# First hand-synchronised version of the whole perceiver layer: latent cross-attention, bank attention and the expert-choice feed-forward, on five engines with raw semaphores

A Trainium2 kernel in raw Bass, reviewed for correctness before it was run.

## The reference

~~~python
import numpy as np
import jax
import jax.numpy as jnp
def _softmax(x, axis=-1):
    return jax.nn.softmax(x, axis=axis)
def _gelu(x):
    return jax.nn.gelu(x, approximate=True)
def _silu(x):
    return jax.nn.silu(x)
def _sigmoid(x):
    return jax.nn.sigmoid(x)
def _layernorm(x, axis=-1, eps=1e-05):
    m = jnp.mean(x, axis=axis, keepdims=True)
    v = jnp.var(x, axis=axis, keepdims=True)
    return (x - m) / jnp.sqrt(v + eps)
def _scatter_add(tgt, idx, src, axis=0):
    return tgt.at[idx].add(src)
def _segment_sum(src, seg, n):
    return jax.ops.segment_sum(src, seg, n)
kernel_name = 'mk_perceiver_d1_seqx_r4_1cd5a0'
def setup_inputs(seed: int=0):
    np.random.seed(seed)
    _w = jnp.asarray
    def _rec_inputs():
        import jax
        import jax.numpy as jnp
        _rk = jax.random.key(seed)
        x = -0.0002928 + 1 * jax.random.normal(jax.random.fold_in(_rk, 1), (4, 64, 256), jnp.float32)
        _lenS = 64 - jax.random.randint(jax.random.fold_in(_rk, 7), (4,), 0, max(1, 64 // 4) + 1, jnp.int32)
        _lenS2 = 1024 - jax.random.randint(jax.random.fold_in(_rk, 8), (4,), 0, max(1, 1024 // 4) + 1, jnp.int32)
        _ctx_512P = jax.random.normal(jax.random.fold_in(_rk, 11), (4, 16, 128), jnp.float32)
        _ctx_512c = jax.random.dirichlet(jax.random.fold_in(_rk, 511), 0.3 * jnp.ones((16,), jnp.float32), (4, 1024))
        _ctx_512t = jnp.einsum('bsk,bkd->bsd', _ctx_512c, _ctx_512P)
        _ctx_512t = _ctx_512t * jax.lax.rsqrt(jnp.mean(jnp.square(_ctx_512t)) + 1e-12) * 0.953939
        ctx_512 = -1.52775e-05 + 0.999936 * (_ctx_512t + 0.3 * jax.random.normal(jax.random.fold_in(_rk, 611), (4, 1024, 128), jnp.float32))
        return (x, ctx_512)
    x, ctx_512 = _rec_inputs()
    def _L0_xattn_setup():
        import jax, jax.numpy as jnp
        import numpy as np
        NUM_HEADS = 16
        HEAD_DIM = 64
        Q_DIM = 256
        KV_DIM = 128
        INNER = NUM_HEADS * HEAD_DIM
        key = jax.random.key(seed)
        ks = jax.random.split(key, 7)
        B, N, M = (32, 128, 512)
        q = jax.random.normal(ks[0], (B, N, Q_DIM), dtype=jnp.float32)
        kv = jax.random.normal(ks[1], (B, M, KV_DIM), dtype=jnp.float32)
        Wq = jax.random.normal(ks[2], (Q_DIM, INNER), dtype=jnp.float32) / np.sqrt(Q_DIM)
        Wk = jax.random.normal(ks[3], (KV_DIM, INNER), dtype=jnp.float32) / np.sqrt(KV_DIM)
        Wv = jax.random.normal(ks[4], (KV_DIM, INNER), dtype=jnp.float32) / np.sqrt(KV_DIM)
        Wo = jax.random.normal(ks[5], (INNER, Q_DIM), dtype=jnp.float32) / np.sqrt(INNER)
        bo = jax.random.normal(ks[6], (Q_DIM,), dtype=jnp.float32) * 0.01
        return {'q': q, 'kv': kv, 'Wq': Wq, 'Wk': Wk, 'Wv': Wv, 'Wo': Wo, 'bo': bo}
    _L0_xattn_all = _L0_xattn_setup()
    _L0_xattn_in = {k: v for k, v in _L0_xattn_all.items() if k in ('Wq', 'Wk', 'Wv', 'Wo', 'bo')}
    del _L0_xattn_all
    def _L0_attn_setup():
        import jax, jax.numpy as jnp
        import numpy as np
        import math
        IN_FEATURES = 256
        OUT_FEATURES = 256
        N_BANK = 2048
        N_LAYER = 12
        N_EMBD = 256
        key = jax.random.key(seed)
        kq, kk, kv = jax.random.split(key, 3)
        q = jax.random.normal(kq, (4, 512, IN_FEATURES), dtype=jnp.float32)
        k = 0.02 * jax.random.normal(kk, (N_BANK, IN_FEATURES), dtype=jnp.float32)
        v_std = 2.0 / N_LAYER / math.sqrt(N_EMBD)
        v = v_std * jax.random.normal(kv, (N_BANK, OUT_FEATURES), dtype=jnp.float32)
        return {'q': q, 'k': k, 'v': v}
    _L0_attn_all = _L0_attn_setup()
    _L0_attn_in = {k: v for k, v in _L0_attn_all.items() if k in ('k', 'v')}
    del _L0_attn_all
    def _L0_ffn_setup():
        import jax, jax.numpy as jnp
        import numpy as np
        DIM = 256
        NUM_EXPERTS = 8
        HIDDEN = 1024
        CAP_FACTOR = 2.0
        B, S = (4, 512)
        key = jax.random.key(seed)
        ks = jax.random.split(key, 6)
        scale_r = 1.0 / np.sqrt(DIM)
        scale_1 = 1.0 / np.sqrt(DIM)
        scale_2 = 1.0 / np.sqrt(HIDDEN)
        return {'x': jax.random.normal(ks[0], (B, S, DIM), dtype=jnp.float32), 'router_w': jax.random.uniform(ks[1], (NUM_EXPERTS, DIM), jnp.float32, -scale_r, scale_r), 'w1': jax.random.uniform(ks[2], (NUM_EXPERTS, DIM, HIDDEN), jnp.float32, -scale_1, scale_1), 'b1': jax.random.uniform(ks[3], (NUM_EXPERTS, HIDDEN), jnp.float32, -scale_1, scale_1), 'w2': jax.random.uniform(ks[4], (NUM_EXPERTS, HIDDEN, DIM), jnp.float32, -scale_2, scale_2), 'b2': jax.random.uniform(ks[5], (NUM_EXPERTS, DIM), jnp.float32, -scale_2, scale_2)}
    _L0_ffn_all = _L0_ffn_setup()
    _L0_ffn_in = {k: v for k, v in _L0_ffn_all.items() if k in ('router_w', 'w1', 'b1', 'w2', 'b2')}
    del _L0_ffn_all
    return {'x': x, 'ctx_512': ctx_512, 'L0_xattn_Wq': _L0_xattn_in['Wq'], 'L0_xattn_Wk': _L0_xattn_in['Wk'], 'L0_xattn_Wv': _L0_xattn_in['Wv'], 'L0_xattn_Wo': _L0_xattn_in['Wo'], 'L0_xattn_bo': _L0_xattn_in['bo'], 'L0_attn_k': _L0_attn_in['k'], 'L0_attn_v': _L0_attn_in['v'], 'L0_ffn_router_w': _L0_ffn_in['router_w'], 'L0_ffn_w1': _L0_ffn_in['w1'], 'L0_ffn_b1': _L0_ffn_in['b1'], 'L0_ffn_w2': _L0_ffn_in['w2'], 'L0_ffn_b2': _L0_ffn_in['b2']}
def reference(x, ctx_512, L0_xattn_Wq, L0_xattn_Wk, L0_xattn_Wv, L0_xattn_Wo, L0_xattn_bo, L0_attn_k, L0_attn_v, L0_ffn_router_w, L0_ffn_w1, L0_ffn_b1, L0_ffn_w2, L0_ffn_b2):
    import jax
    import jax.numpy as jnp
    def _L0_xattn_ref(q, kv, Wq, Wk, Wv, Wo, bo):
        import jax, jax.numpy as jnp
        import numpy as np
        NUM_HEADS = 16
        HEAD_DIM = 64
        Q_DIM = 256
        KV_DIM = 128
        INNER = NUM_HEADS * HEAD_DIM
        B, N, _ = q.shape
        M = kv.shape[1]
        scale = HEAD_DIM ** (-0.5)
        qh = (q @ Wq).reshape(B, N, NUM_HEADS, HEAD_DIM).transpose(0, 2, 1, 3)
        kh = (kv @ Wk).reshape(B, M, NUM_HEADS, HEAD_DIM).transpose(0, 2, 1, 3)
        vh = (kv @ Wv).reshape(B, M, NUM_HEADS, HEAD_DIM).transpose(0, 2, 1, 3)
        scores = jnp.einsum('bhnd,bhmd->bhnm', qh, kh) * scale
        attn = jax.nn.softmax(scores, axis=-1)
        out = jnp.einsum('bhnm,bhmd->bhnd', attn, vh)
        out = out.transpose(0, 2, 1, 3).reshape(B, N, INNER)
        return out @ Wo + bo
    def _L0_attn_ref(q, k, v):
        import jax, jax.numpy as jnp
        import numpy as np
        import math
        IN_FEATURES = 256
        OUT_FEATURES = 256
        N_BANK = 2048
        N_LAYER = 12
        N_EMBD = 256
        scores = jnp.einsum('btd,nd->btn', q, k)
        sqrt_n = jnp.sqrt(jnp.asarray(scores.shape[-1], scores.dtype))
        norm = jnp.linalg.norm(scores, axis=-1, keepdims=True)
        gated = jax.nn.gelu(scores / norm * sqrt_n, approximate=False)
        return jnp.einsum('btn,no->bto', gated, v)
    def _L0_ffn_ref(x, router_w, w1, b1, w2, b2):
        import jax, jax.numpy as jnp
        import numpy as np
        DIM = 256
        NUM_EXPERTS = 8
        HIDDEN = 1024
        CAP_FACTOR = 2.0
        B, S = (4, 512)
        Bz, Sz, Dz = x.shape
        E = router_w.shape[0]
        capacity = max(1, int(Sz * CAP_FACTOR / E) + 1)
        scores = jax.nn.softmax(jnp.einsum('bsd,ed->bse', x, router_w), axis=-1)
        scores_t = jnp.swapaxes(scores, 1, 2)
        gate_vals, sel_idx = jax.lax.top_k(scores_t, capacity)
        b_idx = jnp.arange(Bz)[:, None, None]
        tokens = x[b_idx, sel_idx]
        h = jnp.einsum('becd,edh->bech', tokens, w1) + b1[None, :, None, :]
        h = jax.nn.gelu(h, approximate=False)
        y = jnp.einsum('bech,ehd->becd', h, w2) + b2[None, :, None, :]
        gated = y * gate_vals[..., None]
        out = jnp.zeros_like(x).at[b_idx, sel_idx].add(gated)
        return out
    x = x + _L0_xattn_ref(_layernorm(x, axis=-1), ctx_512, L0_xattn_Wq, L0_xattn_Wk, L0_xattn_Wv, L0_xattn_Wo, L0_xattn_bo)
    x = x + _L0_attn_ref(_layernorm(x, axis=-1), L0_attn_k, L0_attn_v)
    x = x + _L0_ffn_ref(_layernorm(x, axis=-1), L0_ffn_router_w, L0_ffn_w1, L0_ffn_b1, L0_ffn_w2, L0_ffn_b2)
    return x
_drawn_inputs = setup_inputs
def setup_inputs(seed=0):
    import zlib
    import numpy as np
    out = dict(_drawn_inputs(seed))
    spreads = {}
    factors = {'L0_xattn_bo': 6.072, 'L0_ffn_b1': 8.0, 'L0_ffn_b2': 8.0}
    for name, (base, spread) in spreads.items():
        noise = np.random.default_rng([zlib.crc32(name.encode()), seed]).standard_normal(out[name].shape)
        drawn = base * np.exp(spread * noise) if base else spread * noise
        out[name] = jnp.asarray(drawn.astype(out[name].dtype))
    for name, factor in factors.items():
        out[name] = (out[name] * factor).astype(out[name].dtype)
    return out
~~~

## The kernel

A first version; none has passed the check yet.

The kernel runs the three residual sublayers in one block. It folds Wk into the queries, so scores come straight from the context, and applies Wv only after attention has averaged the context. Score tiles pass through a software pipeline: PE computes scores and transposes, DVE takes maxima, ACT exponentiates, and the two halves of each transposed pair are evacuated by ACT and DVE. Setup for the next sublayer (bank-key transposes, first-half projection, second LayerNorm) fills pipeline slack. Experts stream through a four-deep weight ring, three of its slots placed in regions that earlier phases have vacated.

~~~python
from contextlib import ExitStack
import concourse.bass as bass
from concourse import mybir
F32 = mybir.dt.float32
I32 = mybir.dt.int32
ALU = mybir.AluOpType
ACT = mybir.ActivationFunctionType
AX = mybir.AxisListType
P = 128
BANK = 512
EPS = 1e-5
def perceiver_kernel(nc, x, ctx_in, wq, wk, wv, wo, bo, bank_k, bank_v, router_w, w1, b1, w2, b2, out):
    B, SEQ, D = x.shape
    KEYS, CD = ctx_in.shape[1:]
    INNER = wq.shape[1]
    HD = 64
    H = INNER // HD
    NBANK = bank_k.shape[0]
    E, _, HID = w1.shape
    CAP = int(SEQ * 2.0 / E) + 1
    TOK = B * SEQ
    NJ = TOK // P
    DC = D // P
    KC = KEYS // P
    MC = INNER // P
    NB = NBANK // P
    HC = HID // P
    TPB = H * SEQ // P
    TILES = B * TPB
    GT = 4
    GROUPS = TILES // GT
    SLOTS = 2 * CAP
    AS = NJ * SLOTS
    RING = 4
    with ExitStack() as stack:
        def sb(name, shape, dt=F32):
            return stack.enter_context(nc.sbuf_tensor(name, shape, dt))
        def sem(name):
            return stack.enter_context(nc.semaphore(name))
        x_sb = sb("x_sb", [P, NJ, D])
        xn = sb("xn", [P, NJ, D])
        x1 = sb("x1", [P, NJ, D])
        x2 = sb("x2", [P, NJ, D])
        xT = sb("xT", [P, DC, TOK])
        bo_bc = sb("bo_bc", [P, D])
        region_a = sb("region_a", [P, 4096])
        wk_sb = sb("wk_sb", [P, INNER])
        wkT = sb("wkT", [P, MC, CD])
        wv_sb = sb("wv_sb", [P, INNER])
        wo_sb = sb("wo_sb", [P, MC, D])
        region_q = sb("region_q", [P, 4096])
        region_c = sb("region_c", [P, 4096])
        ctxT = sb("ctxT", [P, 2, KEYS])
        region_p = sb("region_p", [P, 3 * KEYS])
        region_t = sb("region_t", [P, 8192])
        rb = sb("rb", [P, BANK])
        aT = sb("aT", [P, MC, P])
        region_0 = sb("region_0", [P, 4096])
        region_1 = sb("region_1", [P, 4096])
        region_k = sb("region_k", [P, 4096])
        v_sb = sb("v_sb", [P, NB, D])
        ident = sb("ident", [P, P])
        rw_sb = sb("rw_sb", [E, D])
        rwT = sb("rwT", [P, DC, E])
        b1_sb = sb("b1_sb", [E * HC, P])
        b1T = sb("b1T", [P, E * HC])
        earlier = sb("earlier", [P, P])
        later = sb("later", [P, P])
        slot_no = sb("slot_no", [P, NJ, AS])
        count17 = sb("count17", [P, CAP], I32)
        bn6 = sb("bn6", [P, NJ, 6])
        mv = sb("mv", [P, NJ, 2])
        vare = sb("vare", [P, NJ])
        rstd = sb("rstd", [P, NJ])
        mhalf = sb("mhalf", [P, 1])
        nmax = sb("nmax", [P, TILES])
        den = sb("den", [P, TILES])
        rden = sb("rden", [P, TILES])
        ssq = sb("ssq", [P, NJ])
        msq = sb("msq", [P, NJ])
        rnorm = sb("rnorm", [P, NJ])
        lmax = sb("lmax", [P, NJ])
        lexp = sb("lexp", [P, NJ, E])
        lsum = sb("lsum", [P, NJ])
        lrec = sb("lrec", [P, NJ])
        prob = sb("prob", [P, NJ, E])
        rank_ge = sb("rank_ge", [P, NJ, E])
        rank_gt = sb("rank_gt", [P, NJ, E])
        rank = sb("rank", [P, NJ, E])
        cmp_junk = sb("cmp_junk", [P, 2, P])
        wq_sb = region_a[:, 0:2048].rearrange("p (c n) -> p c n", c=DC)
        qhT = region_a[:, 2048:4096].rearrange("p (m t) -> p m t", m=MC)
        oT = region_a[:, :].rearrange("p (h t) -> p h t", h=H)
        qt = region_q[:, :].rearrange("p (b h s) -> p b h s", b=B, h=H)
        ctx_sb = region_c[:, :].rearrange("p (b c d) -> p b c d", b=B, c=KC)
        probs = region_p[:, :].rearrange("p (n k) -> p n k", n=3)
        b2_bc = region_p[0:AS, 0:E * D].rearrange("p (e d) -> p e d", e=E)
        pT = region_t[:, :].rearrange("p (n c q) -> p n c q", n=2, c=KC)
        act_bank = region_t[:, 0:4096].rearrange("p (j n) -> p j n", j=NJ)
        actT = region_t[:, 4096:8192].rearrange("p (j i t) -> p j i t", j=NJ, i=NB)
        k_sb = region_1[:, :].rearrange("p (i d) -> p i d", i=NB)
        kT = region_k[:, :].rearrange("p (c n) -> p c n", c=DC)
        rings = [region_0, region_1, region_c, region_q]
        w1_sb = [r[:, 0:2048].rearrange("p (c n) -> p c n", c=DC) for r in rings]
        w2_sb = [r[:, 2048:4096].rearrange("p (m d) -> p m d", m=HC) for r in rings]
        at = 0
        def carve(n):
            nonlocal at
            at += n
            return region_k[:, at - n:at]
        own = carve(NJ * E * SLOTS).rearrange("p (j e s) -> p j e s", j=NJ, e=E)
        xgT = carve(DC * E * AS).rearrange("p (c e s) -> p c e s", c=DC, e=E)
        gated = carve(2 * NJ * AS).rearrange("p (n j s) -> p n j s", n=2, j=NJ)
        gatedT = carve(2 * TOK)[0:AS, :].rearrange("p (n t) -> p n t", n=2)
        y_sb = region_t[0:AS, 0:2 * D].rearrange("p (n d) -> p n d", n=2)
        h_in = region_t[:, 1024:1024 + 2 * HC * AS].rearrange("p (n m s) -> p n m s", n=2, m=HC)
        h_act = region_t[:, 4096:4096 + 2 * HC * AS].rearrange("p (n m s) -> p n m s", n=2, m=HC)
        fin = region_t[:, 6144:6144 + NJ * D].rearrange("p (j d) -> p j d", j=NJ)
        ps = stack.enter_context(nc.psum_tensor("ps", [P, 2, 4 * BANK], F32))
        def bank(r, n, width=BANK):
            return ps[:, r, n * BANK:n * BANK + width]
        def score_ps(g):
            return ps[:, 0, (g % 2) * KEYS:(g % 2 + 1) * KEYS]
        TURN0, TURN1, PV, MISC = range(4)
        x_in, wk_in, wq_in, wv_in, wo_in, bo_in = (sem(f"{n}_in") for n in ("x", "wk", "wq", "wv", "wo", "bo"))
        ctx_ld = [sem(f"ctx{b}_in") for b in range(B)]
        rw_in, b1_in, b2_in, k_in, v_in = (sem(f"{n}_in") for n in ("rw", "b1", "b2", "k", "v"))
        w1_in = [sem(f"w1_slot{n}_in") for n in range(RING)]
        w2_in = [sem(f"w2_slot{n}_in") for n in range(RING)]
        out_done = sem("out_done")
        pool_step = sem("pool_step")
        consts = sem("consts")
        resid = sem("resid")
        var_ok = sem("var_ok")
        rstd_ok = sem("rstd_ok")
        normed = sem("normed")
        turned = sem("turned")
        turn_act = sem("turn_act")
        turn_dve = sem("turn_dve")
        q_ps = sem("q_ps")
        q_act = sem("q_act")
        q_dve = sem("q_dve")
        scored = sem("scored")
        maxed = sem("maxed")
        exped = sem("exped")
        recip = sem("recip")
        misc_ps = sem("misc_ps")
        misc_act = sem("misc_act")
        pv_ps = sem("pv_ps")
        attended = sem("attended")
        wo_ps = sem("wo_ps")
        x1_ok = sem("x1_ok")
        x1T_ps = sem("x1T_ps")
        x1T_ok = sem("x1T_ok")
        vp_ps = sem("vp_ps")
        vp_out = sem("vp_out")
        bank_ps = sem("bank_ps")
        squared = sem("squared")
        gelued = sem("gelued")
        actT_ps = sem("actT_ps")
        actT_act = sem("actT_act")
        actT_dve = sem("actT_dve")
        bank_out = sem("bank_out")
        x2_ok = sem("x2_ok")
        x2T_ps = sem("x2T_ps")
        x2T_ok = sem("x2T_ok")
        logit_ps = sem("logit_ps")
        lmax_ok = sem("lmax_ok")
        lexp_ok = sem("lexp_ok")
        prob_ok = sem("prob_ok")
        spread_ps = sem("spread_ps")
        own_ok = sem("own_ok")
        gather_ps = sem("gather_ps")
        gather_act = sem("gather_act")
        hid_ps = sem("hid_ps")
        hid_in = sem("hid_in")
        hid_ok = sem("hid_ok")
        gated_ok = sem("gated_ok")
        gatedT_ps = sem("gatedT_ps")
        gatedT_ok = sem("gatedT_ok")
        y_ps = sem("y_ps")
        y_ok = sem("y_ok")
        mixed = sem("mixed")
        fin_ok = sem("fin_ok")
        dve_step = sem("dve_step")
        act_step = sem("act_step")
        SETUP = 6
        extras = {TPB * b + 3: ("ctx", b + 1) for b in range(B - 1)}
        extras.update({TILES - 7 + q: ("k", q) for q in range(4)})
        STEPS = TILES + 2
        pair_at, pairs = {}, 0
        for g in range(STEPS):
            if g >= 2:
                pair_at["p", g - 2] = pairs
                pairs += 1
            if g in extras:
                pair_at[extras[g]] = pairs
                pairs += 1
        def even(kind, n):
            return SETUP + 2 * pair_at[kind, n]
        def odd(kind, n):
            return even(kind, n) + 1
        MISC_ORDER = [("r", 0), ("r", 1), ("r", 2), ("r", 3), ("r", 4), ("v", 0), ("v", 1), ("r", 5), ("r", 6), ("r", 7)]
        misc_no = {key: n for n, key in enumerate(MISC_ORDER)}
        block = stack.enter_context(nc.Block())
        @block.sync
        def _(sp):
            def expert(e):
                n = e % RING
                if e < RING:
                    if n == 1:
                        sp.wait_ge(turned, odd("k", 3) + 1)
                    if n == 2:
                        sp.wait_ge(pv_ps, GROUPS)
                    if n == 3:
                        sp.wait_ge(scored, TILES)
                else:
                    sp.wait_ge(y_ps, e - RING + 1)
                sp.dma_start(w1_sb[n], w1[e].rearrange("(c p) n -> p c n", p=P)).then_inc(w1_in[n], 16)
                sp.dma_start(w2_sb[n], w2[e].rearrange("(m p) d -> p m d", p=P)).then_inc(w2_in[n], 16)
            sp.dma_start(x_sb[:, :, :], x.rearrange("(j b) s d -> (b s) j d", j=NJ)).then_inc(x_in, 16)
            sp.dma_start(wk_sb[:, :], wk).then_inc(wk_in, 16)
            sp.dma_start(wq_sb, wq.rearrange("(c p) n -> p c n", p=P)).then_inc(wq_in, 16)
            ctx_v = ctx_in.rearrange("b (p c) d -> b p c d", c=KC)
            sp.dma_start(ctx_sb[:, 0], ctx_v[0]).then_inc(ctx_ld[0], 16)
            sp.dma_start(rw_sb[:, :], router_w).then_inc(rw_in, 16)
            sp.dma_start(b1_sb[:, :], b1.rearrange("e (m p) -> (e m) p", p=P)).then_inc(b1_in, 16)
            sp.dma_start(bo_bc[:, :], bo.rearrange("(a d) -> a d", a=1).to_broadcast([P, D])).then_inc(bo_in, 16)
            for b in range(1, B):
                sp.dma_start(ctx_sb[:, b], ctx_v[b]).then_inc(ctx_ld[b], 16)
            sp.dma_start(wv_sb[:, :], wv).then_inc(wv_in, 16)
            sp.dma_start(wo_sb[:, :, :], wo.rearrange("(m p) d -> p m d", p=P)).then_inc(wo_in, 16)
            sp.dma_start(k_sb, bank_k.rearrange("(p i) d -> p i d", i=NB)).then_inc(k_in, 16)
            sp.dma_start(v_sb[:, :, :], bank_v.rearrange("(p i) d -> p i d", i=NB)).then_inc(v_in, 16)
            expert(0)
            expert(1)
            expert(3)
            sp.wait_ge(turned, odd("p", TILES - 1) + 1)
            sp.dma_start(b2_bc, b2.rearrange("(a e) d -> a e d", a=1).to_broadcast([AS, E, D])).then_inc(b2_in, 16)
            expert(2)
            for e in range(RING, E):
                expert(e)
            out_v = out.rearrange("(j b) s d -> j (b s) d", j=NJ)
            for j in range(NJ):
                sp.wait_ge(fin_ok, j + 1)
                sp.dma_start(out_v[j], fin[:, j]).then_inc(out_done, 16)
            sp.wait_ge(out_done, 16 * NJ)
        @block.gpsimd
        def _(pool):
            steps = 0
            def link(ins):
                nonlocal steps
                steps += 1
                ins.then_inc(pool_step, 1)
                pool.wait_ge(pool_step, steps)
            def power():
                pool.tensor_tensor(rstd[:, lo:hi], vare[:, lo:hi], mhalf[:, 0:1].to_broadcast([P, hi - lo]),
                                   ALU.pow).then_inc(rstd_ok, 1)
            link(pool.memset(mhalf[:, :], -0.5))
            link(pool.memset(ident[:, :], 0.0))
            pool.affine_select(out=ident[:, :], in_=ident[:, :], compare_op=ALU.not_equal, fill=1.0,
                               base=0, pattern=[[-1, P]], channel_multiplier=1).then_inc(consts, 1)
            lo, hi = 0, NJ
            pool.wait_ge(var_ok, 1)
            power()
            pool.wait_ge(bo_in, 16)
            pool.wait_ge(x_in, 16)
            for j in range(NJ):
                pool.tensor_tensor(x1[:, j], x_sb[:, j], bo_bc[:, :], ALU.add).then_inc(resid, 1)
            for m, sign, rows, cols in ((earlier, 1, slice(64, P), slice(0, 64)), (later, -1, slice(0, 64), slice(64, P))):
                link(pool.memset(m[:, :], 1.0))
                link(pool.affine_select(out=m[:, :], in_=m[:, :], compare_op=ALU.is_gt, fill=0.0,
                                        base=0, pattern=[[-sign, P]], channel_multiplier=sign))
                link(pool.memset(m[rows, cols], 0.0))
            link(pool.iota(count17[:, :], pattern=[[1, CAP]], base=0, channel_multiplier=0))
            link(pool.memset(slot_no[:, :, :], -1.0))
            for j in range(NJ):
                for n in range(2):
                    at_ = j * SLOTS + n * CAP
                    link(pool.tensor_copy(slot_no[64 * n:64 * n + 64, j, at_:at_ + CAP], count17[64 * n:64 * n + 64, :]))
            pool.sem_inc(consts, 1)
            n = 1
            for j, kind in ((0, "ln"), (0, "bank"), (1, "ln"), (0, "ln"), (1, "bank"), (1, "ln")):
                lo, hi = j, j + 1
                n += 1
                if kind == "ln":
                    pool.wait_ge(var_ok, n)
                    power()
                else:
                    pool.wait_ge(var_ok, n)
                    pool.tensor_tensor(rnorm[:, lo:hi], msq[:, lo:hi], mhalf[:, 0:1], ALU.pow).then_inc(rstd_ok, 1)
        @block.tensor
        def _(pe):
            def free_unit(u):
                if u >= 2:
                    pe.wait_ge((turn_act, turn_dve)[u % 2], u // 2)
            def turn(u, blocks):
                free_unit(u)
                for dst, src, idn in blocks:
                    mm = pe.transpose(dst, src, idn)
                mm.then_inc(turned, 1)
            def turn_pair(u, sources):
                for half in range(2):
                    turn(u + half, [(bank(1, half)[:, n * P:(n + 1) * P], src, ident[:, :])
                                    for n, src in enumerate(sources[half])])
            def turn_ctx(b, u):
                pe.wait_ge(ctx_ld[b], 16)
                turn_pair(u, [[ctx_sb[:, b, c] for c in range(4 * half, 4 * half + 4)] for half in range(2)])
            pe.wait_ge(consts, 1)
            pe.wait_ge(wk_in, 16)
            turn_pair(0, [[wk_sb[:, m * P:(m + 1) * P] for m in range(4 * half, 4 * half + 4)] for half in range(2)])
            pe.wait_ge(normed, NJ)
            turn(2, [(bank(1, 0)[:, (c * NJ + j) * P:(c * NJ + j + 1) * P], xn[:, j, c * P:(c + 1) * P], ident[:, :])
                     for c in range(DC) for j in range(NJ)])
            pe.wait_ge(rw_in, 16)
            pe.wait_ge(b1_in, 16)
            turn(3, [(bank(1, 1)[:, c * E:(c + 1) * E], rw_sb[:, c * P:(c + 1) * P], ident[0:E, 0:E]) for c in range(DC)]
                 + [(bank(1, 1)[:, 64:64 + E * HC], b1_sb[:, :], ident[0:E * HC, 0:E * HC])])
            turn_ctx(0, 4)
            pe.wait_ge(wq_in, 16)
            pe.wait_ge(turn_act, 2)
            for m in range(MC):
                for c in range(DC):
                    mm = pe.matmul(bank(0, m // 2)[:, (m % 2) * TOK:(m % 2 + 1) * TOK], wq_sb[:, c, m * P:(m + 1) * P],
                                   xT[:, c, :], start=(c == 0), stop=(c == DC - 1))
                if m % 2:
                    mm.then_inc(q_ps, 1)
            pe.wait_ge(turn_dve, 1)
            for m in range(MC):
                if m < 4:
                    pe.wait_ge(q_act, 2)
                    pe.wait_ge(q_dve, 2)
                elif m % 2 == 0:
                    if m == 4:
                        pe.wait_ge(q_act, 4)
                    else:
                        pe.wait_ge(q_dve, 4)
                for r in range(2):
                    b_ = 2 * (m // 2 % 2) + r
                    mm = pe.matmul(bank(0, b_)[:, (m % 2) * TOK:(m % 2 + 1) * TOK], wkT[64 * r:64 * r + 64, m, :],
                                   qhT[64 * r:64 * r + 64, m, :], start=True, stop=True)
                    if m % 2:
                        mm.then_inc(q_ps, 1)
            def scores(g):
                b, t = divmod(g, TPB)
                if g == 0:
                    pe.wait_ge(q_act, 6)
                    pe.wait_ge(q_dve, 6)
                if t == 0:
                    u = 4 if b == 0 else even("ctx", b)
                    pe.wait_ge(turn_act, u // 2 + 1)
                    pe.wait_ge(turn_dve, u // 2 + 1)
                if g >= 2:
                    pe.wait_ge(exped, g - 1)
                for half in range(2):
                    mm = pe.matmul(score_ps(g)[:, half * BANK:(half + 1) * BANK], qt[:, b, 2 * t:2 * t + 2, :],
                                   ctxT[:, b % 2, half * BANK:(half + 1) * BANK], start=True, stop=True)
                mm.then_inc(scored, 1)
            def turn_probs(g):
                pe.wait_ge(exped, g + 1)
                turn_pair(even("p", g), [[probs[:, g % 3, c * P:(c + 1) * P] for c in range(4 * half, 4 * half + 4)]
                                         for half in range(2)])
            def spread_recip(k):
                pe.wait_ge(recip, k + 1)
                n = misc_no["r", k]
                if n:
                    pe.wait_ge(misc_act, n)
                if k == 5:
                    pe.wait_ge(x1_ok, 1)
                for q in range(GT):
                    g = GT * k + q
                    mm = pe.transpose(bank(1, MISC)[:, q * P:(q + 1) * P], rden[:, g:g + 1].to_broadcast([P, P]), ident[:, :])
                mm.then_inc(misc_ps, 1)
            def attend(k, c):
                b = k * GT // TPB
                if c == 0:
                    u = even("p", GT * k + GT - 1)
                    pe.wait_ge(turn_act, u // 2 + 1)
                    pe.wait_ge(turn_dve, u // 2 + 1)
                    if k:
                        pe.wait_ge(attended, k)
                mm = pe.matmul(bank(1, PV), ctx_sb[:, b, c], pT[:, k % 2, c, :], start=(c == 0), stop=(c == KC - 1))
                if c == KC - 1:
                    mm.then_inc(pv_ps, 1)
            def values(j, half):
                if j == 0 and half == 0:
                    pe.wait_ge(wv_in, 16)
                if half == 0:
                    pe.wait_ge(attended, 4 * j + 4)
                if j == 0:
                    dst = bank(1, MISC)
                    pe.wait_ge(misc_act, misc_no["v", half])
                else:
                    dst = bank(1, half)
                    if half == 0:
                        pe.wait_ge(turn_act, odd("p", TILES - 1) // 2 + 1)
                        pe.wait_ge(turn_dve, odd("p", TILES - 1) // 2 + 1)
                for m in range(4 * half, 4 * half + 4):
                    for r in range(2):
                        h = 2 * m + r
                        mm = pe.matmul(dst[64 * r:64 * r + 64, (m % 4) * P:(m % 4 + 1) * P], wv_sb[:, h * HD:(h + 1) * HD],
                                       oT[:, h, j * P:(j + 1) * P], start=True, stop=True)
                mm.then_inc(misc_ps if j == 0 else vp_ps, 1)
            def project(j):
                pe.wait_ge(wo_in, 16)
                if j == 0:
                    pe.wait_ge(misc_act, misc_no["v", 1] + 1)
                else:
                    pe.wait_ge(vp_out, 2)
                    pe.wait_ge(misc_act, len(MISC_ORDER))
                for m in range(MC):
                    mm = pe.matmul(bank(1, MISC)[:, 0:D], aT[:, m, :], wo_sb[:, m, :], start=(m == 0), stop=(m == MC - 1))
                mm.then_inc(wo_ps, 1)
            def turn_x1(j):
                pe.wait_ge(normed, NJ + j + 1)
                dst = bank(1, MISC)
                if j:
                    pe.wait_ge(x1_ok, 2)
                for c in range(DC):
                    mm = pe.transpose(dst[:, c * P:(c + 1) * P], xn[:, j, c * P:(c + 1) * P], ident[:, :])
                mm.then_inc(x1T_ps, 1)
            def bank_scores(j):
                pe.wait_ge(x1T_ok, j + 1)
                if j == 0:
                    pe.wait_ge(turn_act, even("k", 3) // 2 + 1)
                    pe.wait_ge(turn_dve, even("k", 3) // 2 + 1)
                    pe.wait_ge(exped, TILES)
                else:
                    pe.wait_ge(attended, GROUPS)
                    pe.wait_ge(vp_out, 2)
                for n in range(4):
                    for c in range(DC):
                        mm = pe.matmul(bank(j, n), xT[:, c, j * P:(j + 1) * P], kT[:, c, n * BANK:(n + 1) * BANK],
                                       start=(c == 0), stop=(c == DC - 1))
                mm.then_inc(bank_ps, 1)
            def turn_bank(j):
                pe.wait_ge(gelued, j + 1)
                for u in range(4):
                    for n in range(4):
                        i = 4 * u + n
                        mm = pe.transpose(bank(j, u)[:, n * P:(n + 1) * P], act_bank[:, j, i * P:(i + 1) * P], ident[:, :])
                    mm.then_inc(actT_ps, 1)
            def bank_values(j):
                pe.wait_ge(v_in, 16)
                pe.wait_ge(actT_act, 2 * j + 2)
                pe.wait_ge(actT_dve, 2 * j + 2)
                for i in range(NB):
                    mm = pe.matmul(bank(j, 0)[:, 0:D], actT[:, j, i, :], v_sb[:, i, :], start=(i == 0), stop=(i == NB - 1))
                mm.then_inc(bank_out, 1)
            def turn_x2(j):
                pe.wait_ge(normed, 2 * NJ + j + 1)
                for c in range(DC):
                    mm = pe.transpose(bank(j, 1)[:, c * P:(c + 1) * P], xn[:, j, c * P:(c + 1) * P], ident[:, :])
                mm.then_inc(x2T_ps, 1)
            def router(j):
                pe.wait_ge(x2T_ok, j + 1)
                for c in range(DC):
                    mm = pe.matmul(bank(j, 1)[:, D:D + E], xT[:, c, j * P:(j + 1) * P], rwT[:, c, :],
                                   start=(c == 0), stop=(c == DC - 1))
                mm.then_inc(logit_ps, 1)
            def spread_prob(j):
                pe.wait_ge(prob_ok, j + 1)
                for e in range(E):
                    mm = pe.transpose(bank(j, 2 + e // 4)[:, (e % 4) * P:(e % 4 + 1) * P],
                                      prob[:, j, e:e + 1].to_broadcast([P, P]), ident[:, :])
                mm.then_inc(spread_ps, 1)
            def gather(j):
                pe.wait_ge(own_ok, j + 1)
                for c in range(DC):
                    mm = pe.matmul(bank(j, c)[:, 0:E * SLOTS], xn[:, j, c * P:(c + 1) * P], own[:, j],
                                   start=True, stop=True)
                    mm.then_inc(gather_ps, 1)
            def expert_up(e):
                n = e % RING
                pe.wait_ge(w1_in[n], 16 * (e // RING + 1))
                if e == 0:
                    pe.wait_ge(gather_act, NJ * DC)
                if e >= 2:
                    pe.wait_ge(hid_in, 2 * (e - 1))
                for m in range(HC):
                    for c in range(DC):
                        mm = pe.matmul(bank(0, 2 * (e % 2) + m // 4)[:, (m % 4) * AS:(m % 4 + 1) * AS],
                                       w1_sb[n][:, c, m * P:(m + 1) * P], xgT[:, c, e, :],
                                       start=(c == 0), stop=(c == DC - 1))
                    if m % 4 == 3:
                        mm.then_inc(hid_ps, 1)
            def turn_gated(e):
                pe.wait_ge(gated_ok, e + 1)
                if e:
                    pe.wait_ge(gatedT_ok, e)
                for j in range(NJ):
                    mm = pe.transpose(bank(1, 0)[0:AS, j * P:(j + 1) * P], gated[:, e % 2, j, :], ident[:, :])
                mm.then_inc(gatedT_ps, 1)
            def expert_down(e):
                n = e % RING
                pe.wait_ge(w2_in[n], 16 * (e // RING + 1))
                pe.wait_ge(hid_ok, 2 * (e + 1))
                if e:
                    pe.wait_ge(y_ok, e)
                for m in range(HC):
                    mm = pe.matmul(bank(1, 1)[0:AS, 0:D], h_act[:, e % 2, m, :], w2_sb[n][:, m, :],
                                   start=(m == 0), stop=(m == HC - 1))
                mm.then_inc(y_ps, 1)
            def mix(e):
                pe.wait_ge(y_ok, e + 1)
                pe.wait_ge(gatedT_ok, e + 1)
                for j in range(NJ):
                    mm = pe.matmul(bank(1, 2 + j)[:, 0:D], gatedT[:, e % 2, j * P:(j + 1) * P], y_sb[:, e % 2, :],
                                   start=(e == 0), stop=(e == E - 1))
                mm.then_inc(mixed, 1)
            for g in range(STEPS):
                if g >= 2:
                    turn_probs(g - 2)
                if g in extras:
                    kind, n = extras[g]
                    if kind == "ctx":
                        if n >= 2:
                            pe.wait_ge(scored, TPB * (n - 1))
                        turn_ctx(n, even("ctx", n))
                    else:
                        pe.wait_ge(k_in, 16)
                        turn_pair(even("k", n), [[k_sb[:, 4 * n + q, c * P:(c + 1) * P] for q in range(4)]
                                                 for c in range(DC)])
                if g < TILES:
                    scores(g)
                if g >= 6:
                    k, part = divmod(g - 6, GT)
                    if part == 0:
                        spread_recip(k)
                    attend(k, 2 * part)
                    attend(k, 2 * part + 1)
                if g in (23, 24):
                    values(0, g - 23)
                if g == 25:
                    project(0)
                if g == 29:
                    pe.wait_ge(misc_act, misc_no["r", 5] + 1)
                    turn_x1(0)
                if g == 30:
                    pe.wait_ge(x1T_ok, 1)
            bank_scores(0)
            spread_recip(GROUPS - 1)
            for c in range(KC):
                attend(GROUPS - 1, c)
            values(1, 0)
            values(1, 1)
            turn_bank(0)
            project(1)
            bank_values(0)
            turn_x1(1)
            bank_scores(1)
            turn_x2(0)
            router(0)
            turn_bank(1)
            spread_prob(0)
            bank_values(1)
            turn_x2(1)
            router(1)
            gather(0)
            spread_prob(1)
            gather(1)
            turn_gated(0)
            expert_up(0)
            for e in range(E):
                if e + 1 < E:
                    expert_up(e + 1)
                if e:
                    mix(e - 1)
                if e + 1 < E:
                    turn_gated(e + 1)
                expert_down(e)
            mix(E - 1)
        @block.scalar
        def _(act):
            def copy_turned(u, dst, width=BANK):
                act.wait_ge(turned, u + 1)
                act.copy(dst, bank(1, 0, width)).then_inc(turn_act, 1)
            copy_turned(0, wkT[:, 0:4, :])
            copy_turned(2, xT[:, :, :])
            copy_turned(4, ctxT[:, 0, 0:BANK])
            for n in range(2):
                act.wait_ge(q_ps, n + 1)
                act.copy(qhT[:, 2 * n:2 * n + 2, :], bank(0, n)).then_inc(q_act, 1)
            for n in range(2):
                for r in range(2):
                    act.wait_ge(q_ps, 4 + 4 * n + r + 1)
                    act.mul(qt[:, :, 8 * n + r:8 * n + r + 3:2, :],
                            bank(0, r).rearrange("p (h b s) -> p b h s", h=2, b=B), HD ** -0.5).then_inc(q_act, 1)
            def misc_copy(key, dst, src=None):
                act.wait_ge(misc_ps, misc_no[key] + 1)
                act.copy(dst, bank(1, MISC)).then_inc(misc_act, 1)
            def recip_copy(k):
                if k:
                    act.wait_ge(attended, k)
                misc_copy(("r", k), rb[:, :])
            for g in range(STEPS):
                if g >= 2:
                    q = g - 2
                    if q % GT == 0 and q // GT >= 2:
                        act.wait_ge(pv_ps, q // GT - 1)
                    copy_turned(even("p", q), pT[:, q // GT % 2, 0:4, (q % GT) * P:(q % GT + 1) * P])
                if g in extras:
                    kind, n = extras[g]
                    if kind == "ctx":
                        copy_turned(even("ctx", n), ctxT[:, n % 2, 0:BANK])
                    else:
                        copy_turned(even("k", n), kT[:, 0, n * BANK:(n + 1) * BANK])
                if g < TILES:
                    act.wait_ge(maxed, g + 1)
                    if g >= 3:
                        act.wait_ge(turned, odd("p", g - 3) + 1)
                    act.activation(probs[:, g % 3, :], score_ps(g), ACT.Exp, bias=nmax[:, g:g + 1],
                                   accum_out=den[:, g:g + 1]).then_inc(exped, 1)
                if g >= 6 and (g - 6) % GT == 0:
                    recip_copy((g - 6) // GT)
                if g in (23, 24):
                    misc_copy(("v", g - 23), aT[:, 4 * (g - 23):4 * (g - 23) + 4, :])
                if g == 29:
                    act.wait_ge(x1T_ps, 1)
                    act.copy(xT[:, :, 0:P], bank(1, MISC, D)).then_inc(x1T_ok, 1)
            def bank_norm(j):
                act.wait_ge(bank_ps, j + 1)
                if j == 0:
                    act.wait_ge(pv_ps, GROUPS)
                act.activation(act_bank[:, j, :], ps[:, j, :], ACT.Square, accum_out=ssq[:, j:j + 1]).then_inc(squared, 1)
            def bank_gelu(j):
                act.wait_ge(squared, j + 1)
                act.wait_ge(rstd_ok, (3, 6)[j])
                act.activation(act_bank[:, j, :], ps[:, j, :], ACT.Gelu, scale=rnorm[:, j:j + 1]).then_inc(gelued, 1)
            def bank_turned(j):
                for u in range(2):
                    act.wait_ge(actT_ps, 4 * j + u + 1)
                    act.copy(actT[:, j, 4 * u:4 * u + 4, :], bank(j, u)).then_inc(actT_act, 1)
            def x2_turned(j):
                act.wait_ge(x2T_ps, j + 1)
                act.copy(xT[:, :, j * P:(j + 1) * P], bank(j, 1, D)).then_inc(x2T_ok, 1)
            def router_exp(j):
                act.wait_ge(lmax_ok, j + 1)
                act.activation(lexp[:, j, :], bank(j, 1)[:, D:D + E], ACT.Exp, bias=lmax[:, j:j + 1],
                               accum_out=lsum[:, j:j + 1]).then_inc(lexp_ok, 1)
            def gathered(j):
                for c in range(DC):
                    act.wait_ge(gather_ps, DC * j + c + 1)
                    act.copy(xgT[:, c, :, j * SLOTS:(j + 1) * SLOTS],
                             bank(j, c)[:, 0:E * SLOTS].rearrange("p (e s) -> p e s", e=E)).then_inc(gather_act, 1)
            recip_copy(GROUPS - 1)
            bank_norm(0)
            for half in range(2):
                act.wait_ge(vp_ps, half + 1)
                act.copy(aT[:, 4 * half:4 * half + 4, :], bank(1, half)).then_inc(vp_out, 1)
            bank_gelu(0)
            bank_turned(0)
            act.wait_ge(x1T_ps, 2)
            act.copy(xT[:, :, P:2 * P], bank(1, MISC, D)).then_inc(x1T_ok, 1)
            x2_turned(0)
            bank_norm(1)
            bank_gelu(1)
            bank_turned(1)
            router_exp(0)
            x2_turned(1)
            router_exp(1)
            gathered(0)
            gathered(1)
            for e in range(E):
                act.wait_ge(gatedT_ps, e + 1)
                if e >= 2:
                    act.wait_ge(mixed, e - 1)
                act.copy(gatedT[:, e % 2, :], bank(1, 0)[0:AS, 0:TOK]).then_inc(gatedT_ok, 1)
                for half in range(2):
                    act.wait_ge(hid_in, 2 * e + half + 1)
                    if e >= 2:
                        act.wait_ge(y_ps, e - 1)
                    act.activation(h_act[:, e % 2, 4 * half:4 * half + 4, :], h_in[:, e % 2, 4 * half:4 * half + 4, :],
                                   ACT.Gelu).then_inc(hid_ok, 1)
        @block.vector
        def _(dve):
            steps = 0
            def link(ins):
                nonlocal steps
                steps += 1
                ins.then_inc(dve_step, 1)
                dve.wait_ge(dve_step, steps)
            def copy_turned(u, dst, width=BANK):
                dve.wait_ge(turned, u + 1)
                dve.tensor_copy(dst, bank(1, 1, width)).then_inc(turn_dve, 1)
            variances = 0
            def variance(src, js):
                nonlocal variances
                for j in js:
                    link(dve.bn_stats(bn6[:, j, :], src[:, j, :]))
                for j in js:
                    link(dve.bn_aggr(mv[:, j, :], bn6[:, j, :]))
                variances += 1
                dve.tensor_scalar(vare[:, js[0]:js[-1] + 1], mv[:, js[0]:js[-1] + 1, 1], EPS, None,
                                  ALU.add).then_inc(var_ok, 1)
                return variances
            def normalise(src, js, n):
                dve.wait_ge(rstd_ok, n)
                for j in js:
                    dve.tensor_scalar(xn[:, j, :], src[:, j, :], mv[:, j, 0:1], rstd[:, j:j + 1], ALU.subtract,
                                      ALU.mult).then_inc(normed, 1)
            dve.wait_ge(x_in, 16)
            normalise(x_sb, range(NJ), variance(x_sb, range(NJ)))
            copy_turned(1, wkT[:, 4:8, :])
            dve.wait_ge(turned, 4)
            dve.tensor_copy(rwT[:, :, :], bank(1, 1, DC * E))
            dve.tensor_copy(b1T[:, :], bank(1, 1)[:, 64:64 + E * HC]).then_inc(turn_dve, 1)
            copy_turned(5, ctxT[:, 0, BANK:2 * BANK])
            for n in range(2, 4):
                dve.wait_ge(q_ps, n + 1)
                dve.tensor_copy(qhT[:, 2 * n:2 * n + 2, :], bank(0, n)).then_inc(q_dve, 1)
            for n in range(2):
                for r in range(2):
                    dve.wait_ge(q_ps, 4 + 4 * n + 2 + r + 1)
                    dve.tensor_scalar(qt[:, :, 8 * n + 4 + r:8 * n + 4 + r + 3:2, :],
                                      bank(0, 2 + r).rearrange("p (h b s) -> p b h s", h=2, b=B), HD ** -0.5, None,
                                      ALU.mult).then_inc(q_dve, 1)
            def scale_attended(k):
                dve.wait_ge(pv_ps, k + 1)
                dve.wait_ge(misc_act, misc_no["r", k] + 1)
                b, tq = divmod(k, 2)
                dve.tensor_tensor(oT[:, 8 * tq:8 * tq + 8, b * SEQ:(b + 1) * SEQ],
                                  bank(1, PV).rearrange("p (h s) -> p h s", s=SEQ),
                                  rb[:, :].rearrange("p (h s) -> p h s", s=SEQ), ALU.mult).then_inc(attended, 1)
            def residual1(j):
                dve.wait_ge(wo_ps, j + 1)
                dve.wait_ge(resid, NJ)
                dve.tensor_tensor(x1[:, j, :], bank(1, MISC)[:, 0:D], x1[:, j, :], ALU.add).then_inc(x1_ok, 1)
                dve.wait_ge(x1_ok, j + 1)
            def mean_square(j):
                nonlocal variances
                dve.wait_ge(squared, j + 1)
                variances += 1
                dve.tensor_scalar(msq[:, j:j + 1], ssq[:, j:j + 1], 1.0 / NBANK, None, ALU.mult).then_inc(var_ok, 1)
            def bank_turned(j):
                for u in range(2, 4):
                    dve.wait_ge(actT_ps, 4 * j + u + 1)
                    dve.tensor_copy(actT[:, j, 4 * u:4 * u + 4, :], bank(j, u)).then_inc(actT_dve, 1)
            def residual2(j):
                dve.wait_ge(bank_out, j + 1)
                dve.tensor_tensor(x2[:, j, :], bank(j, 0)[:, 0:D], x1[:, j, :], ALU.add).then_inc(x2_ok, 1)
                dve.wait_ge(x2_ok, j + 1)
            def router_max(j):
                dve.wait_ge(logit_ps, j + 1)
                dve.tensor_reduce(lmax[:, j:j + 1], bank(j, 1)[:, D:D + E], AX.X, ALU.max, negate=True).then_inc(lmax_ok, 1)
            def router_prob(j):
                dve.wait_ge(lexp_ok, j + 1)
                link(dve.reciprocal(lrec[:, j:j + 1], lsum[:, j:j + 1]))
                dve.tensor_scalar(prob[:, j, :], lexp[:, j, :], lrec[:, j:j + 1], None, ALU.mult).then_inc(prob_ok, 1)
            def ranks(j):
                dve.wait_ge(spread_ps, j + 1)
                for e in range(E):
                    src = bank(j, 2 + e // 4)[:, (e % 4) * P:(e % 4 + 1) * P]
                    dve.scalar_tensor_tensor(out=cmp_junk[:, 0, :], in0=src, scalar=prob[:, j, e:e + 1], in1=earlier[:, :],
                                             op0=ALU.is_ge, op1=ALU.mult, accum_out=rank_ge[:, j, e:e + 1])
                    last = dve.scalar_tensor_tensor(out=cmp_junk[:, 1, :], in0=src, scalar=prob[:, j, e:e + 1],
                                                    in1=later[:, :], op0=ALU.is_gt, op1=ALU.mult,
                                                    accum_out=rank_gt[:, j, e:e + 1])
                link(last)
                link(dve.tensor_tensor(rank[:, j, :], rank_ge[:, j, :], rank_gt[:, j, :], ALU.add))
                dve.tensor_tensor(own[:, j], slot_no[:, j:j + 1, j * SLOTS:(j + 1) * SLOTS].to_broadcast([P, E, SLOTS]),
                                  rank[:, j, :].rearrange("p (e a) -> p e a", a=1).to_broadcast([P, E, SLOTS]),
                                  ALU.is_equal).then_inc(own_ok, 1)
            for g in range(STEPS):
                if g >= 10 and (g - 10) % GT == 0:
                    scale_attended((g - 10) // GT)
                if g >= 2:
                    q = g - 2
                    if q % GT == 0 and q // GT >= 2:
                        dve.wait_ge(pv_ps, q // GT - 1)
                    copy_turned(odd("p", q), pT[:, q // GT % 2, 4:8, (q % GT) * P:(q % GT + 1) * P])
                if g in extras:
                    kind, n = extras[g]
                    if kind == "ctx":
                        copy_turned(odd("ctx", n), ctxT[:, n % 2, BANK:2 * BANK])
                    else:
                        copy_turned(odd("k", n), kT[:, 1, n * BANK:(n + 1) * BANK])
                if g < TILES:
                    dve.wait_ge(scored, g + 1)
                    dve.tensor_reduce(nmax[:, g:g + 1], score_ps(g), AX.X, ALU.max, negate=True).then_inc(maxed, 1)
                if g >= 5 and (g - 5) % GT == 0:
                    k = (g - 5) // GT
                    dve.wait_ge(exped, GT * k + GT)
                    dve.reciprocal(rden[:, GT * k:GT * k + GT], den[:, GT * k:GT * k + GT]).then_inc(recip, 1)
                if g == 25:
                    residual1(0)
                    ln2 = variance(x1, [0])
                if g == 26:
                    normalise(x1, [0], ln2)
            scale_attended(GROUPS - 2) if (STEPS - 1 - 10) // GT < GROUPS - 2 else None
            mean_square(0)
            scale_attended(GROUPS - 1)
            bank_turned(0)
            residual1(1)
            normalise(x1, [1], variance(x1, [1]))
            residual2(0)
            dve.wait_ge(x1T_ps, 1)
            normalise(x2, [0], variance(x2, [0]))
            mean_square(1)
            router_max(0)
            bank_turned(1)
            router_prob(0)
            ranks(0)
            residual2(1)
            normalise(x2, [1], variance(x2, [1]))
            router_max(1)
            router_prob(1)
            ranks(1)
            def gate(e):
                if e >= 2:
                    dve.wait_ge(gatedT_ps, e - 1)
                for j in range(NJ):
                    last = dve.tensor_scalar(gated[:, e % 2, j, :], slot_no[:, j, :], rank[:, j, e:e + 1],
                                             prob[:, j, e:e + 1], ALU.is_equal, ALU.mult)
                last.then_inc(gated_ok, 1)
            def add_b1(e):
                for half in range(2):
                    dve.wait_ge(hid_ps, 2 * e + half + 1)
                    if e >= 2:
                        dve.wait_ge(hid_ok, 2 * (e - 2) + half + 1)
                    at_ = e * HC + 4 * half
                    dve.tensor_tensor(h_in[:, e % 2, 4 * half:4 * half + 4, :],
                                      bank(0, 2 * (e % 2) + half)[:, 0:4 * AS].rearrange("p (m s) -> p m s", m=4),
                                      b1T[:, at_:at_ + 4].rearrange("p (m a) -> p m a", a=1).to_broadcast([P, 4, AS]),
                                      ALU.add).then_inc(hid_in, 1)
            gate(0)
            add_b1(0)
            dve.wait_ge(b2_in, 16)
            for e in range(E):
                if e + 1 < E:
                    gate(e + 1)
                    add_b1(e + 1)
                dve.wait_ge(y_ps, e + 1)
                if e >= 2:
                    dve.wait_ge(mixed, e - 1)
                dve.tensor_tensor(y_sb[:, e % 2, :], bank(1, 1)[0:AS, 0:D], b2_bc[:, e, :], ALU.add).then_inc(y_ok, 1)
            dve.wait_ge(mixed, E)
            for j in range(NJ):
                dve.tensor_tensor(fin[:, j, :], bank(1, 2 + j)[:, 0:D], x2[:, j, :], ALU.add).then_inc(fin_ok, 1)
_INS = ['x', 'ctx_512', 'L0_xattn_Wq', 'L0_xattn_Wk', 'L0_xattn_Wv', 'L0_xattn_Wo', 'L0_xattn_bo', 'L0_attn_k',
        'L0_attn_v', 'L0_ffn_router_w', 'L0_ffn_w1', 'L0_ffn_b1', 'L0_ffn_w2', 'L0_ffn_b2']
_OUTS = [((4, 64, 256), 'float32')]
def kernel(**inputs):
    import numpy as _np
    import concourse.bacc as _bacc
    from concourse import mybir as _mybir
    from concourse.bass_utils import run_bass_kernel_spmd as _run
    nc = _bacc.Bacc("TRN2", target_bir_lowering=False, num_devices=1)
    arrays, args = {}, []
    for name in _INS:
        a = _np.ascontiguousarray(inputs[name])
        arrays[f"in_{name}_dram"] = a
        args.append(nc.dram_tensor(f"in_{name}_dram", a.shape, _mybir.dt.from_np(a.dtype), kind="ExternalInput").ap())
    for i, (shape, dtype) in enumerate(_OUTS):
        dt = _mybir.dt.from_np(_np.dtype(dtype))
        args.append(nc.dram_tensor(f"out_{i}_dram", shape, dt, kind="ExternalOutput").ap())
    perceiver_kernel(nc, *args)
    r = _run(nc, [arrays], core_ids=[0])
    got = tuple(r.results[0][f"out_{i}_dram"] for i in range(len(_OUTS)))
    return got[0]
~~~

## The check

The check is the build for the chip, then a run in the instruction-level simulator with its race detector on. The run must end, and the outputs must be finite and agree with the reference within bounds. The ways it can end:

A. it passes
B. a data race: two accesses to the same memory (SBUF, PSUM or DRAM) that nothing orders, a PSUM bank conflict among them
C. a semaphore race: a wait that different increments can meet, or an increment or clear that is not ordered with a wait and can change what the wait sees
D. deadlock or hang: instructions wait on each other for ever, whether the build finds the cycle, the simulator stops, or the run times out
E. NaN or inf turns up in an output or on the way
F. wrong values: finite, but they differ from the reference by more than the check allows
G. a read of memory that was never written or still holds another tile's data, or an access out of bounds
H. the build refuses the kernel: no space, an operand or instruction that the hardware rules do not allow, or a check of the builder such as low-precision accumulation
I. the chip stops the program with an error

## The review, before the run

**Space and shapes.** The SBUF tensors total about 52,990 words per partition with 32-byte padding, roughly 207 KiB. The Trainium skill's SBUF page gives about 208 KiB usable, so it fits narrowly. `ps` takes all eight banks. The `region_k` carve uses 544+1088+272+512 = 2416 of 4096 words. About 80 semaphores are used.

**Setup and queries.** `q_ps` reaches 4, then 12. The ACT waits 5, 6, 9, 10 and DVE waits 7, 8, 11, 12 match banks 0/1 and 2/3 and the head slices. The two row tiles of one `m` go to different banks. Safe.

**Score pipeline.** `score_ps` reuse waits on `exped` g-1. `probs` slots wait on `turned` of tile g-3. `pT` halves wait on `pv_ps` k-1. `ctxT` reuse waits on `scored`. `free_unit` holds each transpose bank until it is copied. `rb` waits on `attended`. Safe.

**LayerNorm handshake.** `var_ok` and `rstd_ok` both run 1..7 in the same order on DVE and Pool, and `bank_gelu` waits (3, 6) match. DVE never waits on `consts`, but `rstd_ok` ≥ 2 follows Pool's linked constant writes. Safe.

**Region reuse.** DMAs into `region_1`, `region_q`, `region_c` and `region_p` wait on the last readers. The `y_ps` ring count e-3 is right. Safe.

**Deadlock.** The tail was walked: `attended` 7, `pv_ps` 8, `squared` 1, `attended` 8, `vp_ps`, `gelued`, `wo_ps` 2, `normed` 4..6. No cycle was found, nor one in the expert loop.

**Bank (1, MISC), steps 29 and 30.** This bank is shared by `spread_recip`, `values(0)`, `project` and `turn_x1`.

- At g = 29 PE runs `turn_x1(0)` into it. ACT then does `act.copy(xT[:, :, 0:P], bank(1, MISC, D)).then_inc(x1T_ok, 1)` at the end of its step 29, after exp(29).
- At g = 30, (30-6) divides to k = 6, part 0, so PE runs `spread_recip(6)` and rewrites the same bank.
- Its waits are `recip` ≥ 7 and `misc_act` ≥ 8. ACT met count 8 with the r5 copy at step 26. The x1T copy increments `x1T_ok`, not `misc_act`.
- The guard `if g == 30: pe.wait_ge(x1T_ok, 1)` stands after `spread_recip` and both `attend` calls of that step.
- Other PE waits in step 30 reach only exp(28) (`exped` ≥ 29) and ACT's p27 copy, both earlier in ACT's stream. `recip` 7 rests on `exped` ≥ 28.

Nothing therefore orders ACT's read of MISC before PE's overwrite. In time PE probably arrives later, since it first has eight fp32 transposes and two 512-column score matmuls. Values may survive, but a detector that asks for an ordering will object.

**Bank (1, 0), gather to gate.** `gather(1)` writes `bank(1, 0)[:, 0:272]`, and ACT's `gathered(1)` reads it and increments `gather_act`. PE next issues `turn_gated(0)`, which writes `bank(1, 0)[0:AS, ...]`. For e = 0 its only wait is `gated_ok` ≥ 1, from DVE's `gate(0)`, which depends on ranks and not on ACT's `gathered(1)`. The wait `gather_act` ≥ 4 sits in `expert_up(0)`, one call later. Here real overlap is plausible: one 272-column matmul separates the first `gather_ps` of this pair from the new write. The skill's PSUM page says such bank-and-quadrant overlap raises a collision error.

**Remaining banks.** `bank_scores(1)` covers vp, PV and x1T. `expert_down(0)` is ordered through `hid_ok`, and `mix(0)` through `y_ok`. Safe.

**Numerics.** Token and key permutations are consistent. Rank ties follow top-k order, slot markers of -1 never match a rank, and `rnorm` equals sqrt(n)/norm. Repeated writes to `cmp_junk` are same-engine and in order. No unwritten read was found.

**Build.** Copies between [P,4,128] and [P,512] views, and the tight SBUF fit, are the only build doubts.

**Least trusted place:** the MISC hand-over at g = 30, closely followed by `turn_gated(0)` issued ahead of `expert_up(0)`.

A 4%, B 83%, C 1%, D 2%, E 1%, F 2%, G 1%, H 5%, I 1%

Forecast: B

## The result

The version failed with a data race.

~~~text
PsumBankConflict: PSUM bank conflict (core 0): Activation READ(ps) and the earlier PE WRITE(ps) both use PSUM bank 7, partitions 0-31, and nothing orders them: the earlier instruction is PE instruction #507 and engine Activation is only synchronized with PE instructions through #493. Two engines may not access one 2048-byte PSUM bank within the same 32-partition quadrant at the same time, reads included and whether or not their bytes overlap (here partitions 0-127 on PE and 0-127 on Activation): the bank is one single-ported RAM per partition and the hardware does not arbitrate. On trn2 the NEFF runs to completion and NRT reports TRAINIUM_NC_ERROR_TYPE_PSUM_COLLISION (NRT_EXEC_COMPLETED_WITH_ERR, code 1004), a colliding read can return corrupted data and a colliding Activation or DVE write is mostly dropped; measured for every pairing of a PE write, an Activation read or write and a DVE read or write in one block, clean across quadrants and across banks. Order the two with a semaphore wait, or put them on different banks. (neuron-cc's scheduler fences such pairs, in a pass concourse does not run; Tile serializes the accesses to each PSUM bank.)
Prior Instruction I-867 :  PE Matmult out=[dt.float32@ps_set+3968:[[4096, 128], [1, 128]]] in=[dt.float32@ident_set:[[128, 128], [1, 128]], dt.float32@rden_set+27:[[32, 128], [0, 128]]] start_tensor_calc=True stop_tensor_calc=True is_transpose=True tile_size=(128, 128) tile_position=(0, 0)  update:S[misc_ps]++1
Current Instruction I-1595 : ACT TensorCopy wait:S[x1T_ps]>=1 out=[dt.float32@xT_set:[[512, 128], [256, 2], [1, 128]]] in=[dt.float32@ps_set+3584:[[4096, 128], [1, 256]]]  update:S[x1T_ok]++1
~~~

## The repair

A later version passed the same check. Against the failing version:

~~~diff
--- before.py
+++ after.py
@@ -87,9 +87,9 @@
         rank_ge = sb("rank_ge", [P, NJ, E])
         rank_gt = sb("rank_gt", [P, NJ, E])
         rank = sb("rank", [P, NJ, E])
-        cmp_junk = sb("cmp_junk", [P, 2, P])
         wq_sb = region_a[:, 0:2048].rearrange("p (c n) -> p c n", c=DC)
         qhT = region_a[:, 2048:4096].rearrange("p (m t) -> p m t", m=MC)
+        compared = region_a[:, 0:2 * E * P].rearrange("p (n e t) -> p n e t", n=2, e=E)
         oT = region_a[:, :].rearrange("p (h t) -> p h t", h=H)
         qt = region_q[:, :].rearrange("p (b h s) -> p b h s", b=B, h=H)
         ctx_sb = region_c[:, :].rearrange("p (b c d) -> p b c d", b=B, c=KC)
@@ -367,6 +367,8 @@
                     pe.wait_ge(misc_act, n)
                 if k == 5:
                     pe.wait_ge(x1_ok, 1)
+                if k == 6:
+                    pe.wait_ge(x1T_ok, 1)
                 for q in range(GT):
                     g = GT * k + q
                     mm = pe.transpose(bank(1, MISC)[:, q * P:(q + 1) * P], rden[:, g:g + 1].to_broadcast([P, P]), ident[:, :])
@@ -536,8 +538,6 @@
                 if g == 29:
                     pe.wait_ge(misc_act, misc_no["r", 5] + 1)
                     turn_x1(0)
-                if g == 30:
-                    pe.wait_ge(x1T_ok, 1)
             bank_scores(0)
             spread_recip(GROUPS - 1)
             for c in range(KC):
@@ -559,8 +559,8 @@
             gather(0)
             spread_prob(1)
             gather(1)
+            expert_up(0)
             turn_gated(0)
-            expert_up(0)
             for e in range(E):
                 if e + 1 < E:
                     expert_up(e + 1)
@@ -751,9 +751,9 @@
                 dve.wait_ge(spread_ps, j + 1)
                 for e in range(E):
                     src = bank(j, 2 + e // 4)[:, (e % 4) * P:(e % 4 + 1) * P]
-                    dve.scalar_tensor_tensor(out=cmp_junk[:, 0, :], in0=src, scalar=prob[:, j, e:e + 1], in1=earlier[:, :],
+                    dve.scalar_tensor_tensor(out=compared[:, 0, e, :], in0=src, scalar=prob[:, j, e:e + 1], in1=earlier[:, :],
                                              op0=ALU.is_ge, op1=ALU.mult, accum_out=rank_ge[:, j, e:e + 1])
-                    last = dve.scalar_tensor_tensor(out=cmp_junk[:, 1, :], in0=src, scalar=prob[:, j, e:e + 1],
+                    last = dve.scalar_tensor_tensor(out=compared[:, 1, e, :], in0=src, scalar=prob[:, j, e:e + 1],
                                                     in1=later[:, :], op0=ALU.is_gt, op1=ALU.mult,
                                                     accum_out=rank_gt[:, j, e:e + 1])
                 link(last)
~~~

## Which parts matter

Each of these was run through the same check:

- only the part of the repair at lines 370 to 370 (from `for q in range(GT):`) of the failing version: failed with a data race ("RaceCondition: Single-core race (core 0) / WRITE(cmp_junk) without proper synchronization with prior op WRITE(cmp_junk) which is DVE instruction #129, but this WRITE is only synchronized with DVE instructions through #128. / Prior Instruction I-1999 : DVE TensorScalarPtr wait:S[spread_ps]>=1 out=[dt.float32@cmp_junk_set:[[256, 128], [1, 128]], dt.float32@rank_ge_set:[[16, 128], [1, 1]]] in=[dt.float32@ps_set+1024:[[4096, 128], [1, 128]], dt.float32@prob_set:[[16, 128], [1, 1]], dt.float32@earlier_set:[[128, 128], [1, 128]]] op0=AluOpType.is_ge reverse0=F")
- only the part of the repair at lines 539 to 540 (from `if g == 30:`) of the failing version: failed with a data race, as before
- only the part of the repair at lines 562 to 563 (from `turn_gated(0)`) of the failing version: failed with a data race, as before
- the repair without its part at lines 370 to 370 (from `for q in range(GT):`) of the failing version: failed with a data race, as before
- the repair without its part at lines 539 to 540 (from `if g == 30:`) of the failing version: passed the check
- the repair without its part at lines 562 to 563 (from `turn_gated(0)`) of the failing version: failed with a data race, as before

## Why

**The fault.** PSUM bank 7 is `bank(1, MISC)`. The tensor row is 4096 words and this bank starts at 2048 + 3·512 = 3584, the base of the Activation read in the message. Two uses of the bank follow each other with nothing ordering the reader of the first before the writer of the second.

- At g = 29 PE runs `turn_x1(0)` into the bank. ACT, after exp(29) in its own step 29, copies it out with `act.copy(xT[:, :, 0:P], bank(1, MISC, D)).then_inc(x1T_ok, 1)`.
- At g = 30, `divmod(g - 6, GT)` gives k = 6, part 0, so PE runs `spread_recip(6)` into the same bank.

The message confirms the pair. The PE write takes `rden_set+27`, and 27 = 4·6 + 3 is the last transpose of k = 6. It lands at 3968 = 3584 + 3·128. The Activation instruction waits on `x1T_ps` ≥ 1 and updates `x1T_ok`.

The instruction numbers also fit. If #493 is the last transpose of `turn_x1(0)`, then the eight transposes of `turn_probs(28)`, the two matmuls of `scores(30)` and the four of `spread_recip(6)` make 14, and 493 + 14 = 507. This count takes waits to have no numbers of their own.

`spread_recip(6)` waited for `recip` ≥ 7 and `misc_act` ≥ 8. The eighth `misc_act` comes from the r5 copy at g = 26. The x1T copy increments `x1T_ok`, not `misc_act`. The wait meant for this hand-over, `if g == 30:` with `pe.wait_ge(x1T_ok, 1)`, stands after `spread_recip(k)` in the same loop trip, so it comes too late.

**The repair.** It holds three separate fixes and one tidy-up.

- `if k == 6:` with `pe.wait_ge(x1T_ok, 1)`, inside `spread_recip` ahead of the transposes, cures the reported conflict: ACT's read must finish before PE writes. With this part alone, the check goes on to a different race, on `cmp_junk`. The repair without it fails with a data race.
- The move from `cmp_junk` to `compared` removes that next race. The printed prior write reads `prob_set` and `ps_set+1024` with no further offset, which is j = 0, e = 0. By the code, the e = 1 comparison writes the same half of `cmp_junk` with no wait between them; the later instruction is not printed. In `compared` every e has its own 128 columns, carved from `region_a`. Because no reader of the junk exists, this removes an unordered overlap of writes that could not change a result. The repair without this part was not run.
- Issuing `expert_up(0)` before `turn_gated(0)` orders a third pair. `gather(1)` leaves its first half in `bank(1, 0)`. ACT copies it out and raises `gather_act`, while `turn_gated(0)` overwrites the bank after waiting only for `gated_ok` ≥ 1. The wait for `gather_act` ≥ 4 is in `expert_up(0)`, so the swap puts it first. The repair without the swap fails with a data race, and the swap alone does not get past the failure.
- Deleting the `if g == 30:` wait has nothing to do with the cure. The repair passes with that wait kept, and the deletion alone fails.

**Not settled.** Several partial runs print only that they failed with a data race, so the pair each one stopped on is inferred from code. That holds for the `bank(1, 0)` pair in the run without the swap. No run shows what values the failing version would have produced.

## On a chip

Yes, if the two accesses meet in time: the Trainium skill's PSUM page says a TensorE write and a ScalarE read of one bank and quadrant at the same time raise `PSUM_COLLISION`, the run ends with status 1004, and the read mostly returns wrong data. By the code, if PE's transposes land first, ACT copies spread reciprocals into `xT` in place of the normalised rows, and the `bank(1, 0)` pair has the same form. For the `cmp_junk` writes nothing shown indicates harm, since no instruction reads them.

## The review in hindsight

The review chose B and named the pair the tool reported. The deciding step was to compare the semaphores `spread_recip(6)` waits on with the one the x1T copy raises, and then to see that the guard "stands after `spread_recip` and both `attend` calls of that step". Its second suspect, `turn_gated(0)` ahead of `expert_up(0)`, is supported by the failed run without that swap.

It has one real error: "Repeated writes to `cmp_junk` are same-engine and in order." That took program order on DVE as enough. With the first race fixed alone, the check stops exactly there. The code shows it: both comparisons reuse `cmp_junk[:, 0, :]` and `cmp_junk[:, 1, :]` for every e, and `link(last)` comes only after the loop, although the author's `link` elsewhere waits after a single DVE instruction.

The guess "In time PE probably arrives later" was also weak. Up to `spread_recip(6)`, PE's step 30 needs nothing later from ACT than exp(28) and the p27 copy, which stands just before exp(29), so the transposes and score matmuls can run beside the 1024-column exp(29) that ACT must finish before its copy. The tool lists the PE write as the earlier of the two. The forecast did not rest on this guess.

## What to carry to other kernels

When a PSUM bank passes between several users, list its users in issue order and check that each new writer waits, before its first instruction, for the last reader on each engine to finish. A wait that is present but placed after the write, or inside the next helper called, does not order that write. Do the same for scratch outputs that no one reads: two writes from one engine to the same bytes with no wait between them were refused here, and separate slots removed the overlap. After finding one race, keep looking, because the check stops at the first and this kernel held three.
